# Rescheduled tail of the last chunk: branch-major second half, with end layers split by column tile between the Scalar and Vector engines

A Trainium2 kernel in raw Bass, reviewed for correctness before it was run.

## The reference

~~~python
import numpy as np
import jax
import jax.numpy as jnp
def _softmax(x, axis=-1):
    return jax.nn.softmax(x, axis=axis)
def _gelu(x):
    return jax.nn.gelu(x, approximate=True)
def _silu(x):
    return jax.nn.silu(x)
def _sigmoid(x):
    return jax.nn.sigmoid(x)
def _layernorm(x, axis=-1, eps=1e-05):
    m = jnp.mean(x, axis=axis, keepdims=True)
    v = jnp.var(x, axis=axis, keepdims=True)
    return (x - m) / jnp.sqrt(v + eps)
def _scatter_add(tgt, idx, src, axis=0):
    return tgt.at[idx].add(src)
def _segment_sum(src, seg, n):
    return jax.ops.segment_sum(src, seg, n)
kernel_name = 'mk_adj_resnorm_d1_adj_r2_ec4b5b'
def setup_inputs(seed: int=0):
    np.random.seed(seed)
    _w = jnp.asarray
    def _rec_inputs():
        import jax
        import jax.numpy as jnp
        _gk = jax.random.key(seed)
        x = -0.0005207 + 1.001 * jax.random.normal(jax.random.fold_in(_gk, 1), (4096, 128), jnp.float32)
        _a = jax.random.bernoulli(jax.random.fold_in(_gk, 2), 0.00195312, (4096, 4096))
        _a = jnp.logical_or(_a, jnp.swapaxes(_a, -1, -2))
        _a = jnp.logical_or(_a, jnp.eye(4096, dtype=bool))
        _af = _a.astype(jnp.float32)
        _af = _af * jax.random.uniform(jax.random.fold_in(_gk, 3), (4096, 4096), jnp.float32, 0.05, 1)
        adj = _af
        return (x, adj)
    x, adj = _rec_inputs()
    def _L0_gnn_setup():
        import jax, jax.numpy as jnp
        import numpy as np
        N = 4096
        D = 128
        L = 3
        def _cxin_conv(x, a, eps, W, b):
            ax = a @ x
            h = ax + (1.0 + eps[0]) * ax
            for i in range(L):
                h = jax.nn.relu(h @ W[i].T + b[i])
            return h
        key = jax.random.key(seed)
        ks = jax.random.split(key, 8)
        s = 1.0 / np.sqrt(D)
        return {'x1': jax.random.normal(ks[0], (N, D), jnp.float32), 'x2': jax.random.normal(ks[1], (N, D), jnp.float32), 'G1': jax.random.uniform(ks[2], (N, N), jnp.float32), 'G2': jax.random.uniform(ks[3], (N, N), jnp.float32), 'eps1': jnp.zeros((1,), jnp.float32), 'eps2': jnp.zeros((1,), jnp.float32), 'W1': jax.random.normal(ks[4], (L, D, D), jnp.float32) * s, 'b1': jnp.zeros((L, D), jnp.float32), 'W2': jax.random.normal(ks[5], (L, D, D), jnp.float32) * s, 'b2': jnp.zeros((L, D), jnp.float32), 'Wm': jax.random.normal(ks[6], (D, 2 * D), jnp.float32) * (1.0 / np.sqrt(2 * D)), 'bm': jnp.zeros((D,), jnp.float32)}
    _L0_gnn_all = _L0_gnn_setup()
    _L0_gnn_in = {k: v for k, v in _L0_gnn_all.items() if k in ('x2', 'eps1', 'eps2', 'W1', 'b1', 'W2', 'b2', 'Wm', 'bm')}
    del _L0_gnn_all
    return {'x': x, 'adj': adj, 'L0_gnn_x2': _L0_gnn_in['x2'], 'L0_gnn_eps1': _L0_gnn_in['eps1'], 'L0_gnn_eps2': _L0_gnn_in['eps2'], 'L0_gnn_W1': _L0_gnn_in['W1'], 'L0_gnn_b1': _L0_gnn_in['b1'], 'L0_gnn_W2': _L0_gnn_in['W2'], 'L0_gnn_b2': _L0_gnn_in['b2'], 'L0_gnn_Wm': _L0_gnn_in['Wm'], 'L0_gnn_bm': _L0_gnn_in['bm']}
def reference(x, adj, L0_gnn_x2, L0_gnn_eps1, L0_gnn_eps2, L0_gnn_W1, L0_gnn_b1, L0_gnn_W2, L0_gnn_b2, L0_gnn_Wm, L0_gnn_bm):
    import jax
    import jax.numpy as jnp
    def _L0_gnn_ref(x1, x2, G1, G2, eps1, eps2, W1, b1, W2, b2, Wm, bm):
        import jax, jax.numpy as jnp
        import numpy as np
        N = 4096
        D = 128
        L = 3
        def _cxin_conv(x, a, eps, W, b):
            ax = a @ x
            h = ax + (1.0 + eps[0]) * ax
            for i in range(L):
                h = jax.nn.relu(h @ W[i].T + b[i])
            return h
        out1 = _cxin_conv(x1, G1, eps1, W1, b1)
        out2 = _cxin_conv(x2, G2, eps2, W2, b2)
        merged = jnp.concatenate((out1, out2), axis=1)
        return merged @ Wm.T + bm
    x = _layernorm(x + _L0_gnn_ref(x, L0_gnn_x2, adj, adj, L0_gnn_eps1, L0_gnn_eps2, L0_gnn_W1, L0_gnn_b1, L0_gnn_W2, L0_gnn_b2, L0_gnn_Wm, L0_gnn_bm), axis=-1)
    return x
_drawn_inputs = setup_inputs
def setup_inputs(seed=0):
    import zlib
    import numpy as np
    out = dict(_drawn_inputs(seed))
    spreads = {'L0_gnn_b1': (0.0, 0.1), 'L0_gnn_b2': (0.0, 0.1), 'L0_gnn_bm': (0.0, 0.1)}
    factors = {}
    for name, (base, spread) in spreads.items():
        noise = np.random.default_rng([zlib.crc32(name.encode()), seed]).standard_normal(out[name].shape)
        drawn = base * np.exp(spread * noise) if base else spread * noise
        out[name] = jnp.asarray(drawn.astype(out[name].dtype))
    for name, factor in factors.items():
        out[name] = (out[name] * factor).astype(out[name].dtype)
    return out
~~~

## The kernel before

This version passed the check below.

~~~python
import concourse.bass as bass
from concourse import mybir
from contextlib import ExitStack
P = 128
def graph_layer_kernel(nc, xs, adj, eps, w1, b1, w2, b2, wm, bm, out):
    F32, F32R, BF16 = mybir.dt.float32, mybir.dt.float32r, mybir.dt.bfloat16
    ALU, ACT = mybir.AluOpType, mybir.ActivationFunctionType
    CHUNKS, GROUPS, _, _ = adj.shape
    _, N, D = xs.shape
    TILES = N // P
    GK = TILES // GROUPS
    CT = TILES // CHUNKS
    CW = CT * P
    HT = CT // 2
    HW = HT * P
    LAYERS = w1.shape[1]
    RAW, SPLIT = 4, 8
    LAST = CHUNKS - 1
    EPS = 1e-5
    WARM = 9
    out_tiles = out.rearrange("(p t) d -> p t d", p=P)
    out_chunks = out.rearrange("(p c t) d -> c p t d", p=P, t=CT)
    x_tiles = xs.rearrange("b (p t) d -> p b t d", p=P)
    ctx = ExitStack()
    with ctx:
        def sb(name, shape, dt=F32):
            return ctx.enter_context(nc.sbuf_tensor(name, shape, dt))
        def pb(name, shape):
            return ctx.enter_context(nc.psum_tensor(name, shape, F32))
        def sem(name):
            return ctx.enter_context(nc.semaphore(name))
        a_raw = sb("a_raw", [P, RAW, GK * CW])
        a_hi = sb("a_hi", [P, SPLIT, GK * CW], F32R)
        a_lo = sb("a_lo", [P, SPLIT, GK * CW], F32R)
        x_raw = sb("x_raw", [P, 2, TILES, D])
        x_hi = sb("x_hi", [P, 2, TILES, D], F32R)
        x_lo = sb("x_lo", [P, 2, TILES, D], F32R)
        w_raw = sb("w_raw", [P, 2 * LAYERS + 2, D])
        w_hi = sb("w_hi", [P, 2 * LAYERS, D], F32R)
        w_lo = sb("w_lo", [P, 2 * LAYERS, D], F32R)
        wm_parts = sb("wm_parts", [P, 2, 2, D], F32R)
        bias = sb("bias", [P, 2, LAYERS])
        eps_in = sb("eps_in", [P, 2])
        two_eps = sb("two_eps", [P, 2])
        bm_all = sb("bm_all", [P, D])
        var_eps = sb("var_eps", [P, 1])
        table_warm = sb("table_warm", [P, 1])
        pe_warm = sb("pe_warm", [P, CW], BF16)
        h = sb("h", [P, 2, CW])
        h_hi = sb("h_hi", [P, 2, CW], F32R)
        h_lo = sb("h_lo", [P, 2, CW], F32R)
        y = sb("y", [P, CT, D])
        y_out = sb("y_out", [P, CT, D])
        stats = sb("stats", [P, CT, 6])
        mean_var = sb("mean_var", [P, CT, 2])
        std = sb("std", [P, CT])
        rstd = sb("rstd", [P, CT])
        ps_ax = [pb(f"ps_ax{b}", [P, CW]) for b in range(2)]
        ps_z = [pb(f"ps_z{b}", [P, CW]) for b in range(2)]
        ps_m = pb("ps_m", [P, CT, 2, D])
        ps_ax_end = [pb(f"ps_ax_end{b}", [P, CW]) for b in range(2)]
        ps_m_end = ps_ax[0]
        x_landed = [sem(f"x_landed{g}") for g in range(GROUPS)]
        tile_landed = [sem(f"tile_landed{s}") for s in range(RAW * GK)]
        raw_landed = [sem(f"raw_landed{s}") for s in range(RAW)]
        w_landed = sem("w_landed")
        small_landed = sem("small_landed")
        bm_landed = sem("bm_landed")
        stored = sem("stored")
        last_stored = sem("last_stored")
        x_hi_ready = sem("x_hi_ready")
        x_lo_ready = sem("x_lo_ready")
        x_res_ready = sem("x_res_ready")
        w_hi_ready = sem("w_hi_ready")
        w_lo_ready = sem("w_lo_ready")
        const_ready = sem("const_ready")
        two_eps_ready = sem("two_eps_ready")
        pe_warm_ready = sem("pe_warm_ready")
        hi_ready = sem("hi_ready")
        lo_ready = sem("lo_ready")
        group_used = sem("group_used")
        ax_done = sem("ax_done")
        z_done = sem("z_done")
        h_ready = sem("h_ready")
        h_hi_ready = sem("h_hi_ready")
        h_lo_ready = sem("h_lo_ready")
        m_done = sem("m_done")
        y_hi_done = sem("y_hi_done")
        y_ready = sem("y_ready")
        stats_done = sem("stats_done")
        var_done = sem("var_done")
        std_done = sem("std_done")
        rstd_done = sem("rstd_done")
        y_out_ready = sem("y_out_ready")
        end_h_ready = [sem(f"end_h_ready{b}") for b in range(2)]
        end_z_done = [sem(f"end_z_done{b}") for b in range(2)]
        def split_count(c, g):
            return c * GROUPS + (TILES - GROUPS + g + 1)
        block = ctx.enter_context(nc.Block())
        @block.sync
        def _(sp):
            for g in range(GROUPS):
                tiles = slice(g * GK, (g + 1) * GK)
                sp.dma_start(x_raw[:, :, tiles, :], x_tiles[:, :, tiles, :]).then_inc(x_landed[g], 16)
                if g >= RAW:
                    sp.wait_ge(lo_ready, (g - RAW + 1) * GK)
                for k in range(GK):
                    sp.dma_start(a_raw[:, g % RAW, k * CW:(k + 1) * CW],
                                 adj[0, g, :, k * CW:(k + 1) * CW]).then_inc(tile_landed[g % RAW * GK + k], 16)
            with sp.Fori(1, LAST) as c:
                for g in range(GROUPS):
                    sp.wait_ge(lo_ready, split_count(c, g - RAW))
                    sp.dma_start(a_raw[:, g % RAW], adj[bass.ds(c, 1), g].rearrange("o p n -> p (o n)")).then_inc(raw_landed[g % RAW], 16)
            for g in range(GROUPS):
                sp.wait_ge(lo_ready, split_count(LAST, g - RAW))
                sp.dma_start(a_raw[:, g % RAW], adj[LAST, g]).then_inc(raw_landed[g % RAW], 16)
            for half in range(2):
                sp.wait_ge(y_out_ready, LAST + half + 1)
                tiles = slice(half * HT, (half + 1) * HT)
                sp.dma_start(out_chunks[LAST, :, tiles, :], y_out[:, tiles, :]).then_inc(last_stored, 16)
            sp.wait_ge(stored, 16 * LAST)
            sp.wait_ge(last_stored, 32)
        @block.gpsimd
        def _(pool):
            pool.wait_ge(x_hi_ready, 2)
            pool.dma_start(w_raw[:, 0:LAYERS], w1).then_inc(w_landed, 16)
            pool.dma_start(w_raw[:, LAYERS:2 * LAYERS], w2).then_inc(w_landed, 16)
            pool.dma_start(w_raw[:, 2 * LAYERS:], wm).then_inc(w_landed, 16)
            pool.dma_start(bias[:, 0], b1).then_inc(small_landed, 16)
            pool.dma_start(bias[:, 1], b2).then_inc(small_landed, 16)
            pool.dma_start(eps_in[:], eps[None, :].broadcast_to([P, 2])).then_inc(small_landed, 16)
            pool.dma_start(bm_all[:], bm[None, :].broadcast_to([P, D])).then_inc(bm_landed, 16)
            pool.wait_ge(bm_landed, 16)
            for c in range(CHUNKS):
                pool.wait_ge(x_lo_ready, (c + 1) * CT // GK)
                rows = x_raw[:, 0, c * CT:(c + 1) * CT, :]
                nc.gpsimd.tensor_tensor(rows, rows, bm_all[:, None, :].broadcast_to([P, CT, D]),
                                        ALU.add).then_inc(x_res_ready, 1)
            with pool.Fori(0, LAST) as c:
                pool.wait_ge(y_out_ready, c + 1)
                pool.dma_start(out_chunks[bass.ds(c, 1)].rearrange("o p t d -> p (o t d)"),
                               y_out[:].rearrange("p t d -> p (t d)")).then_inc(stored, 16)
        @block.scalar
        def _(act):
            def split_hi(c, g):
                act.wait_ge(raw_landed[g % RAW], (c * (GROUPS // RAW) + (g // RAW + 1 - GROUPS // RAW)) * 16)
                act.wait_ge(group_used, c * GROUPS + (g - SPLIT + 1))
                nc.scalar.activation(a_hi[:, g % SPLIT], a_raw[:, g % RAW], ACT.Copy).then_inc(hi_ready, 1)
            def ax_hi(s, last_group, w):
                for b in range(2):
                    if b == 0:
                        act.wait_ge(ax_done, s + 1)
                    else:
                        act.wait_ge(group_used, last_group)
                    nc.scalar.activation(h_hi[:, b, 0:w], ps_ax[b][:, 0:w], ACT.Copy,
                                         scale=two_eps[:, b:b + 1]).then_inc(h_hi_ready, 1)
            def relu(s, l, w):
                for b in range(2):
                    act.wait_ge(z_done, s * (2 * LAYERS) + (2 * l + b + 1))
                    nc.scalar.activation(h[:, b, 0:w], ps_z[b][:, 0:w], ACT.Relu,
                                         bias=bias[:, b, l:l + 1]).then_inc(h_ready, 1)
            def std_dev(s, tiles):
                act.wait_ge(var_done, s + 1)
                nc.scalar.activation(std[:, tiles], mean_var[:, tiles, 1], ACT.Sqrt,
                                     bias=var_eps[:]).then_inc(std_done, 1)
            act.wait_ge(const_ready, 1)
            nc.scalar.activation(table_warm[:], var_eps[:], ACT.Sqrt)
            for g in range(GROUPS):
                tiles = slice(g * GK, (g + 1) * GK)
                act.wait_ge(x_landed[g], 16)
                nc.scalar.activation(x_hi[:, :, tiles, :], x_raw[:, :, tiles, :], ACT.Copy).then_inc(x_hi_ready, 1)
                for k in range(GK):
                    act.wait_ge(tile_landed[g % RAW * GK + k], (g // RAW + 1) * 16)
                    if g >= SPLIT and k == 0:
                        act.wait_ge(group_used, g - SPLIT + 1)
                    cols = slice(k * CW, (k + 1) * CW)
                    nc.scalar.activation(a_hi[:, g % SPLIT, cols], a_raw[:, g % RAW, cols],
                                         ACT.Copy).then_inc(hi_ready, 1)
                if g == GROUPS - 2:
                    act.wait_ge(w_landed, 48)
                    nc.scalar.activation(w_hi[:], w_raw[:, 0:2 * LAYERS], ACT.Copy)
                    nc.scalar.activation(wm_parts[:, :, 0, :], w_raw[:, 2 * LAYERS:], ACT.Copy).then_inc(w_hi_ready, 1)
                    act.wait_ge(small_landed, 48)
                    act.wait_ge(two_eps_ready, 1)
            with act.Fori(1, LAST) as c:
                split_hi(c, 0)
                split_hi(c, 1)
                ax_hi(c - 1, c * GROUPS, CW)
                for l in range(LAYERS):
                    split_hi(c, 2 * l + 2)
                    split_hi(c, 2 * l + 3)
                    relu(c - 1, l, CW)
                for g in range(2 * LAYERS + 2, 2 * LAYERS + 7):
                    split_hi(c, g)
                std_dev(c - 1, slice(0, CT))
                for g in range(2 * LAYERS + 7, GROUPS):
                    split_hi(c, g)
            for half, (s, w) in enumerate(((LAST - 1, CW), (LAST, HW))):
                g = half * (GROUPS // 2)
                split_hi(LAST, g)
                split_hi(LAST, g + 1)
                if half == 1:
                    act.wait_ge(m_done, LAST)
                ax_hi(s, LAST * GROUPS + g, w)
                for l in range(LAYERS):
                    split_hi(LAST, g + 2 * l + 2)
                    split_hi(LAST, g + 2 * l + 3)
                    if half == 1 and l == 0:
                        std_dev(LAST - 1, slice(0, CT))
                    relu(s, l, w)
            act.wait_ge(ax_done, LAST + 2)
            nc.scalar.activation(h[:, 0, HW:], ps_ax_end[0][:, 0:HW], ACT.Copy,
                                 scale=two_eps[:, 0:1]).then_inc(end_h_ready[0], 1)
            std_dev(LAST, slice(0, HT))
            for l in range(LAYERS):
                act.wait_ge(end_z_done[0], l + 1)
                nc.scalar.activation(h[:, 0, HW:], ps_z[0][:, HW:], ACT.Relu,
                                     bias=bias[:, 0, l:l + 1]).then_inc(end_h_ready[0], 1)
            std_dev(LAST + 1, slice(HT, CT))
        @block.vector
        def _(dve):
            def split_lo(c, g):
                dve.wait_ge(hi_ready, split_count(c, g))
                nc.vector.tensor_tensor(a_lo[:, g % SPLIT], a_raw[:, g % RAW], a_hi[:, g % SPLIT].bitcast(F32),
                                        ALU.subtract).then_inc(lo_ready, 1)
            def ax_lo(s, w):
                for b in range(2):
                    dve.wait_ge(h_hi_ready, s * (2 * LAYERS + 2) + (b + 1))
                    nc.vector.scalar_tensor_tensor(out=h_lo[:, b, 0:w], in0=ps_ax[b][:, 0:w],
                                                   scalar=two_eps[:, b:b + 1], in1=h_hi[:, b, 0:w].bitcast(F32),
                                                   op0=ALU.mult, op1=ALU.subtract).then_inc(h_lo_ready, 1)
            def split_h(s, l, w):
                for b in range(2):
                    n = 2 * l + b + 1
                    dve.wait_ge(h_ready, s * (2 * LAYERS) + n)
                    nc.vector.tensor_copy(h_hi[:, b, 0:w], h[:, b, 0:w]).then_inc(h_hi_ready, 1)
                    dve.wait_ge(h_hi_ready, s * (2 * LAYERS + 2) + (2 + n))
                    nc.vector.tensor_tensor(h_lo[:, b, 0:w], h[:, b, 0:w], h_hi[:, b, 0:w].bitcast(F32),
                                            ALU.subtract).then_inc(h_lo_ready, 1)
            def norm_sum(s, rows, tiles):
                dve.wait_ge(m_done, s + 1)
                nc.vector.tensor_tensor(y[:, tiles, :], ps_m[:, tiles, 0, :], rows, ALU.add).then_inc(y_hi_done, 1)
                dve.wait_ge(y_hi_done, s + 1)
                nc.vector.tensor_tensor(y[:, tiles, :], ps_m[:, tiles, 1, :], y[:, tiles, :], ALU.add).then_inc(y_ready, 1)
            def norm_stats(s, tiles):
                dve.wait_ge(y_ready, s + 1)
                for t in range(tiles.start, tiles.stop):
                    last = nc.vector.bn_stats(stats[:, t, :], y[:, t, :])
                last.then_inc(stats_done, 1)
            def norm_var(tiles):
                for t in range(tiles.start, tiles.stop):
                    last = nc.vector.bn_aggr(mean_var[:, t, :], stats[:, t, :])
                last.then_inc(var_done, 1)
            def norm_apply(s, tiles):
                dve.wait_ge(std_done, s + 1)
                nc.vector.reciprocal(rstd[:, tiles], std[:, tiles]).then_inc(rstd_done, 1)
                dve.wait_ge(rstd_done, s + 1)
                for t in range(tiles.start, tiles.stop):
                    last = nc.vector.tensor_scalar(y_out[:, t, :], y[:, t, :], mean_var[:, t, 0:1], rstd[:, t:t + 1],
                                                   ALU.subtract, ALU.mult)
                last.then_inc(y_out_ready, 1)
            ALL, HALF, OTHER_HALF = slice(0, CT), slice(0, HT), slice(HT, CT)
            nc.vector.memset(pe_warm[:], 0.0).then_inc(pe_warm_ready, 1)
            nc.vector.memset(var_eps[:], EPS).then_inc(const_ready, 1)
            for g in range(GROUPS):
                tiles = slice(g * GK, (g + 1) * GK)
                dve.wait_ge(x_hi_ready, g + 1)
                nc.vector.tensor_tensor(x_lo[:, :, tiles, :], x_raw[:, :, tiles, :], x_hi[:, :, tiles, :].bitcast(F32),
                                        ALU.subtract).then_inc(x_lo_ready, 1)
                for k in range(GK):
                    dve.wait_ge(hi_ready, g * GK + k + 1)
                    cols = slice(k * CW, (k + 1) * CW)
                    nc.vector.tensor_tensor(a_lo[:, g % SPLIT, cols], a_raw[:, g % RAW, cols],
                                            a_hi[:, g % SPLIT, cols].bitcast(F32), ALU.subtract).then_inc(lo_ready, 1)
                if g == GROUPS - 2:
                    dve.wait_ge(w_hi_ready, 1)
                    nc.vector.tensor_tensor(w_lo[:], w_raw[:, 0:2 * LAYERS], w_hi[:].bitcast(F32), ALU.subtract)
                    nc.vector.tensor_tensor(wm_parts[:, :, 1, :], w_raw[:, 2 * LAYERS:],
                                            wm_parts[:, :, 0, :].bitcast(F32), ALU.subtract).then_inc(w_lo_ready, 1)
                if g == GROUPS - 3:
                    dve.wait_ge(small_landed, 48)
                    nc.vector.tensor_scalar(two_eps[:], eps_in[:], 1.0, 1.0, ALU.add, ALU.add).then_inc(two_eps_ready, 1)
            dve.wait_ge(two_eps_ready, 1)
            dve.wait_ge(x_res_ready, CHUNKS)
            with dve.Fori(1, LAST) as c:
                split_lo(c, 0)
                split_lo(c, 1)
                ax_lo(c - 1, CW)
                for l in range(LAYERS):
                    split_lo(c, 2 * l + 2)
                    split_lo(c, 2 * l + 3)
                    split_h(c - 1, l, CW)
                for g in range(2 * LAYERS + 2, 2 * LAYERS + 5):
                    split_lo(c, g)
                norm_sum(c - 1, x_raw[:, 0, bass.ds((c - 1) * CT, CT), :], ALL)
                norm_stats(c - 1, ALL)
                dve.wait_ge(stats_done, c)
                split_lo(c, 2 * LAYERS + 5)
                norm_var(ALL)
                split_lo(c, 2 * LAYERS + 6)
                norm_apply(c - 1, ALL)
                for g in range(2 * LAYERS + 7, GROUPS - 1):
                    split_lo(c, g)
                dve.wait_ge(stored, c * 16)
                split_lo(c, GROUPS - 1)
            for half, (s, w) in enumerate(((LAST - 1, CW), (LAST, HW))):
                g = half * (GROUPS // 2)
                split_lo(LAST, g)
                split_lo(LAST, g + 1)
                ax_lo(s, w)
                for l in range(LAYERS):
                    split_lo(LAST, g + 2 * l + 2)
                    split_lo(LAST, g + 2 * l + 3)
                    if half == 1 and l == 0:
                        norm_sum(LAST - 1, x_raw[:, 0, (LAST - 1) * CT:LAST * CT, :], ALL)
                        norm_stats(LAST - 1, ALL)
                        dve.wait_ge(stats_done, LAST)
                        norm_var(ALL)
                    split_h(s, l, w)
                    if half == 1 and l == 0:
                        norm_apply(LAST - 1, ALL)
            norm_sum(LAST, x_raw[:, 0, LAST * CT:LAST * CT + HT, :], HALF)
            norm_stats(LAST, HALF)
            dve.wait_ge(stats_done, LAST + 1)
            norm_var(HALF)
            dve.wait_ge(group_used, CHUNKS * GROUPS)
            nc.vector.tensor_scalar(h[:, 1, HW:], ps_ax_end[1][:, 0:HW], two_eps[:, 1:2], None,
                                    ALU.mult).then_inc(end_h_ready[1], 1)
            dve.wait_ge(stored, LAST * 16)
            norm_apply(LAST, HALF)
            for l in range(LAYERS):
                dve.wait_ge(end_z_done[1], l + 1)
                nc.vector.tensor_scalar(h[:, 1, HW:], ps_z[1][:, HW:], bias[:, 1, l:l + 1], 0.0,
                                        ALU.add, ALU.max).then_inc(end_h_ready[1], 1)
            dve.wait_ge(m_done, LAST + 2)
            nc.vector.tensor_tensor(y[:, OTHER_HALF, :], ps_m_end[:, 0:HW].rearrange("p (t d) -> p t d", d=D),
                                    x_raw[:, 0, LAST * CT + HT:, :], ALU.add).then_inc(y_ready, 1)
            norm_stats(LAST + 1, OTHER_HALF)
            dve.wait_ge(stats_done, LAST + 2)
            norm_var(OTHER_HALF)
            norm_apply(LAST + 1, OTHER_HALF)
        @block.tensor
        def _(pe):
            def matmul3(dst, w_parts, m_parts, start, stop):
                (wh, wl), (mh, ml) = w_parts, m_parts
                nc.tensor.matmul(dst, wh, mh, start=start, stop=False)
                nc.tensor.matmul(dst, wl, mh, start=False, stop=False)
                return nc.tensor.matmul(dst, wh, ml, start=False, stop=stop)
            def adj_branch(ps, b, g, t0, tiles, w):
                for k in range(tiles):
                    t = t0 + k
                    cols = slice(k * w, (k + 1) * w)
                    last = matmul3(ps[b][:, 0:w], (x_hi[:, b, t, :], x_lo[:, b, t, :]),
                                   (a_hi[:, g % SPLIT, cols], a_lo[:, g % SPLIT, cols]), t == 0, t == TILES - 1)
                return last
            def adj_pair(c, l, between=None):
                halves = isinstance(c, int) and c == LAST
                tiles, w = (2 * GK, HW) if halves else (GK, CW)
                in_half = GROUPS // 2 if halves else GROUPS
                ps = ps_ax_end if halves and 2 * l >= in_half else ps_ax
                for b in range(2):
                    if l == 0:
                        pe.wait_ge(h_lo_ready, (c - 1) * (2 * LAYERS + 2) + (b + 1))
                    for g in (2 * l, 2 * l + 1):
                        if b == 0:
                            pe.wait_ge(lo_ready, split_count(c, g))
                        last = adj_branch(ps, b, g, g % in_half * tiles, tiles, w)
                        if b == 1:
                            last.then_inc(group_used, 1)
                        elif g % in_half == in_half - 1:
                            last.then_inc(ax_done, 1)
                    if b == 0 and between:
                        between()
            def layer(s, l, w):
                for b in range(2):
                    pe.wait_ge(h_lo_ready, s * (2 * LAYERS + 2) + (2 * l + b + 1))
                    i = b * LAYERS + l
                    matmul3(ps_z[b][:, 0:w], (w_hi[:, i, :], w_lo[:, i, :]), (h_hi[:, b, 0:w], h_lo[:, b, 0:w]),
                            True, True).then_inc(z_done, 1)
            def merge(s, tiles):
                pe.wait_ge(h_lo_ready, s * (2 * LAYERS + 2) + (2 * LAYERS + 2))
                for t in range(tiles):
                    cols = slice(t * P, (t + 1) * P)
                    dst = ps_m[:, t].rearrange("p a d -> p (a d)")
                    for b in range(2):
                        wm_b = wm_parts[:, b].rearrange("p a d -> p (a d)")
                        nc.tensor.matmul(dst, h_hi[:, b, cols], wm_b, start=b == 0, stop=False)
                        last = nc.tensor.matmul(dst, h_lo[:, b, cols], wm_b, start=False, stop=b == 1)
                last.then_inc(m_done, 1)
            PAIRS = GROUPS // 2
            pe.wait_ge(pe_warm_ready, 1)
            for _ in range(WARM):
                nc.tensor.matmul(ps_z[0][:], pe_warm[:, 0:P], pe_warm[:], start=True, stop=True)
            for t in range(TILES - 2 * GK):
                g, k = divmod(t, GK)
                cols = slice(k * CW, (k + 1) * CW)
                hi, lo = a_hi[:, g % SPLIT, cols], a_lo[:, g % SPLIT, cols]
                if k == 0:
                    pe.wait_ge(x_lo_ready, g + 1)
                pe.wait_ge(hi_ready, t + 1)
                for b in range(2):
                    nc.tensor.matmul(ps_ax[b][:], x_hi[:, b, t, :], hi, start=t == 0, stop=False)
                    nc.tensor.matmul(ps_ax[b][:], x_lo[:, b, t, :], hi, start=False, stop=False)
                pe.wait_ge(lo_ready, t + 1)
                for b in range(2):
                    last = nc.tensor.matmul(ps_ax[b][:], x_hi[:, b, t, :], lo, start=False, stop=False)
                if k == GK - 1:
                    last.then_inc(group_used, 1)
            pe.wait_ge(x_lo_ready, GROUPS)
            pe.wait_ge(lo_ready, TILES)
            for b in range(2):
                for g in (GROUPS - 2, GROUPS - 1):
                    last = adj_branch(ps_ax, b, g, g * GK, GK, CW)
                    if b == 1:
                        last.then_inc(group_used, 1)
                if b == 0:
                    last.then_inc(ax_done, 1)
            pe.wait_ge(w_lo_ready, 1)
            with pe.Fori(1, LAST) as c:
                adj_pair(c, 0)
                for l in range(LAYERS):
                    layer(c - 1, l, CW)
                    adj_pair(c, l + 1)
                merge(c - 1, CT)
                for l in range(LAYERS + 1, PAIRS):
                    adj_pair(c, l)
            for l in range(LAYERS):
                adj_pair(LAST, l)
                layer(LAST - 1, l, CW)
            adj_pair(LAST, LAYERS)
            merge(LAST - 1, CT)
            for l in range(LAYERS):
                adj_pair(LAST, PAIRS // 2 + l)
                layer(LAST, l, HW)
            adj_pair(LAST, PAIRS - 1, between=lambda: merge(LAST, HT))
            for l in range(LAYERS):
                for b in range(2):
                    pe.wait_ge(end_h_ready[b], l + 1)
                    nc.tensor.matmul(ps_z[b][:, HW:], w_raw[:, b * LAYERS + l, :], h[:, b, HW:],
                                     start=True, stop=True).then_inc(end_z_done[b], 1)
            for b in range(2):
                pe.wait_ge(end_h_ready[b], LAYERS + 1)
                for t in range(HT):
                    cols = slice(HW + t * P, HW + (t + 1) * P)
                    last = nc.tensor.matmul(ps_m_end[:, t * D:(t + 1) * D], h[:, b, cols], w_raw[:, 2 * LAYERS + b, :],
                                            start=b == 0 and t == 0, stop=b == 1 and t == HT - 1)
            last.then_inc(m_done, 1)
def kernel(x, adj, L0_gnn_x2, L0_gnn_eps1, L0_gnn_eps2, L0_gnn_W1, L0_gnn_b1, L0_gnn_W2, L0_gnn_b2, L0_gnn_Wm,
           L0_gnn_bm):
    import numpy as np
    import concourse.bacc as bacc
    from concourse.bass_utils import run_bass_kernel_spmd
    n, d = x.shape
    tiles, chunk_tiles, groups = n // P, 4, 16
    chunks, group_tiles, half_tiles = tiles // chunk_tiles, tiles // groups, chunk_tiles // 2
    by_tile = np.asarray(adj).reshape(P, chunks, chunk_tiles, P, tiles).transpose(1, 4, 3, 2, 0)
    blocks = np.empty((chunks, groups, P, group_tiles * chunk_tiles * P), adj.dtype)
    blocks[:-1] = (by_tile[:-1].reshape(chunks - 1, groups, group_tiles, P, chunk_tiles, P)
                   .transpose(0, 1, 3, 2, 4, 5).reshape(blocks[:-1].shape))
    blocks[-1] = (by_tile[-1].reshape(groups // 2, 2 * group_tiles, P, 2, half_tiles, P)
                  .transpose(3, 0, 2, 1, 4, 5).reshape(blocks[-1].shape))
    layers = lambda w: np.asarray(w).transpose(2, 0, 1)
    arrays = {
        "xs": np.stack([np.asarray(x), np.asarray(L0_gnn_x2)]),
        "adj": blocks,
        "eps": np.concatenate([np.asarray(L0_gnn_eps1), np.asarray(L0_gnn_eps2)]),
        "w1": layers(L0_gnn_W1),
        "b1": np.asarray(L0_gnn_b1).T,
        "w2": layers(L0_gnn_W2),
        "b2": np.asarray(L0_gnn_b2).T,
        "wm": np.asarray(L0_gnn_Wm).reshape(d, 2, d).transpose(2, 1, 0),
        "bm": np.asarray(L0_gnn_bm),
    }
    arrays = {f"in_{k}": np.ascontiguousarray(v) for k, v in arrays.items()}
    nc = bacc.Bacc("TRN2", target_bir_lowering=False, num_devices=1)
    args = [nc.dram_tensor(k, v.shape, mybir.dt.from_np(v.dtype), kind="ExternalInput").ap() for k, v in arrays.items()]
    out = nc.dram_tensor("out", (n, d), mybir.dt.float32, kind="ExternalOutput").ap()
    graph_layer_kernel(nc, *args, out)
    r = run_bass_kernel_spmd(nc, [arrays], core_ids=[0])
    return r.results[0]["out"]
~~~

## The change

The last chunk's second half now runs all of branch 0's adjacency products first and all of branch 1's after them. Branch 0's three dense layers can then hide under branch 1's adjacency matmuls. Each end layer is cut into two 128-column tiles: the Scalar engine handles tile 0 through `ps_z[0]` and the Vector engine handles tile 1 through `ps_z[1]`, each with its own pair of semaphores. The final merge accumulates per branch into `ps_m_end`, so only branch 1's layers and its merge stay exposed at the end.

~~~diff
--- before.py
+++ after.py
@@ -91,10 +91,13 @@
         var_done = sem("var_done")
         std_done = sem("std_done")
         rstd_done = sem("rstd_done")
         y_out_ready = sem("y_out_ready")
-        end_h_ready = [sem(f"end_h_ready{b}") for b in range(2)]
-        end_z_done = [sem(f"end_z_done{b}") for b in range(2)]
+        end_ax_ready = sem("end_ax_ready")
+        end_h_ready = [sem(f"end_h_ready{u}") for u in range(HT)]
+        end_z_done = [sem(f"end_z_done{u}") for u in range(HT)]
+        def end_cols(u):
+            return slice(HW + u * P, HW + (u + 1) * P)
         def split_count(c, g):
             return c * GROUPS + (TILES - GROUPS + g + 1)
         block = ctx.enter_context(nc.Block())
         @block.sync
@@ -194,29 +197,32 @@
                     split_hi(c, g)
                 std_dev(c - 1, slice(0, CT))
                 for g in range(2 * LAYERS + 7, GROUPS):
                     split_hi(c, g)
-            for half, (s, w) in enumerate(((LAST - 1, CW), (LAST, HW))):
-                g = half * (GROUPS // 2)
+            split_hi(LAST, 0)
+            split_hi(LAST, 1)
+            ax_hi(LAST - 1, LAST * GROUPS, CW)
+            for l in range(LAYERS):
+                split_hi(LAST, 2 * l + 2)
+                split_hi(LAST, 2 * l + 3)
+                relu(LAST - 1, l, CW)
+            for g in range(2 * LAYERS + 2, GROUPS - 2):
                 split_hi(LAST, g)
-                split_hi(LAST, g + 1)
-                if half == 1:
-                    act.wait_ge(m_done, LAST)
-                ax_hi(s, LAST * GROUPS + g, w)
+            act.wait_ge(m_done, LAST)
+            ax_hi(LAST, LAST * GROUPS + GROUPS // 2, HW)
+            split_hi(LAST, GROUPS - 2)
+            split_hi(LAST, GROUPS - 1)
+            relu(LAST, 0, HW)
+            std_dev(LAST - 1, slice(0, CT))
+            for l in range(1, LAYERS):
+                relu(LAST, l, HW)
+            for b in range(2):
+                if b == 0:
+                    std_dev(LAST, slice(0, HT))
                 for l in range(LAYERS):
-                    split_hi(LAST, g + 2 * l + 2)
-                    split_hi(LAST, g + 2 * l + 3)
-                    if half == 1 and l == 0:
-                        std_dev(LAST - 1, slice(0, CT))
-                    relu(s, l, w)
-            act.wait_ge(ax_done, LAST + 2)
-            nc.scalar.activation(h[:, 0, HW:], ps_ax_end[0][:, 0:HW], ACT.Copy,
-                                 scale=two_eps[:, 0:1]).then_inc(end_h_ready[0], 1)
-            std_dev(LAST, slice(0, HT))
-            for l in range(LAYERS):
-                act.wait_ge(end_z_done[0], l + 1)
-                nc.scalar.activation(h[:, 0, HW:], ps_z[0][:, HW:], ACT.Relu,
-                                     bias=bias[:, 0, l:l + 1]).then_inc(end_h_ready[0], 1)
+                    act.wait_ge(end_z_done[0], b * LAYERS + l + 1)
+                    nc.scalar.activation(h[:, b, end_cols(0)], ps_z[0][:, 0:P], ACT.Relu,
+                                         bias=bias[:, b, l:l + 1]).then_inc(end_h_ready[0], 1)
             std_dev(LAST + 1, slice(HT, CT))
         @block.vector
         def _(dve):
             def split_lo(c, g):
@@ -302,37 +308,44 @@
                 for g in range(2 * LAYERS + 7, GROUPS - 1):
                     split_lo(c, g)
                 dve.wait_ge(stored, c * 16)
                 split_lo(c, GROUPS - 1)
-            for half, (s, w) in enumerate(((LAST - 1, CW), (LAST, HW))):
-                g = half * (GROUPS // 2)
+            split_lo(LAST, 0)
+            split_lo(LAST, 1)
+            ax_lo(LAST - 1, CW)
+            for l in range(LAYERS):
+                split_lo(LAST, 2 * l + 2)
+                split_lo(LAST, 2 * l + 3)
+                split_h(LAST - 1, l, CW)
+            for g in range(2 * LAYERS + 2, GROUPS - 2):
                 split_lo(LAST, g)
-                split_lo(LAST, g + 1)
-                ax_lo(s, w)
+            ax_lo(LAST, HW)
+            split_lo(LAST, GROUPS - 2)
+            split_lo(LAST, GROUPS - 1)
+            split_h(LAST, 0, HW)
+            norm_sum(LAST - 1, x_raw[:, 0, (LAST - 1) * CT:LAST * CT, :], ALL)
+            norm_stats(LAST - 1, ALL)
+            dve.wait_ge(stats_done, LAST)
+            norm_var(ALL)
+            split_h(LAST, 1, HW)
+            norm_apply(LAST - 1, ALL)
+            split_h(LAST, 2, HW)
+            for b in range(2):
+                dve.wait_ge(ax_done, LAST + 2 + b)
+                nc.vector.tensor_scalar(h[:, b, HW:], ps_ax_end[b][:, 0:HW], two_eps[:, b:b + 1], None,
+                                        ALU.mult).then_inc(end_ax_ready, 1)
                 for l in range(LAYERS):
-                    split_lo(LAST, g + 2 * l + 2)
-                    split_lo(LAST, g + 2 * l + 3)
-                    if half == 1 and l == 0:
-                        norm_sum(LAST - 1, x_raw[:, 0, (LAST - 1) * CT:LAST * CT, :], ALL)
-                        norm_stats(LAST - 1, ALL)
-                        dve.wait_ge(stats_done, LAST)
-                        norm_var(ALL)
-                    split_h(s, l, w)
-                    if half == 1 and l == 0:
-                        norm_apply(LAST - 1, ALL)
-            norm_sum(LAST, x_raw[:, 0, LAST * CT:LAST * CT + HT, :], HALF)
-            norm_stats(LAST, HALF)
-            dve.wait_ge(stats_done, LAST + 1)
-            norm_var(HALF)
-            dve.wait_ge(group_used, CHUNKS * GROUPS)
-            nc.vector.tensor_scalar(h[:, 1, HW:], ps_ax_end[1][:, 0:HW], two_eps[:, 1:2], None,
-                                    ALU.mult).then_inc(end_h_ready[1], 1)
-            dve.wait_ge(stored, LAST * 16)
-            norm_apply(LAST, HALF)
-            for l in range(LAYERS):
-                dve.wait_ge(end_z_done[1], l + 1)
-                nc.vector.tensor_scalar(h[:, 1, HW:], ps_z[1][:, HW:], bias[:, 1, l:l + 1], 0.0,
-                                        ALU.add, ALU.max).then_inc(end_h_ready[1], 1)
+                    if b == 0 and l == 0:
+                        norm_sum(LAST, x_raw[:, 0, LAST * CT:LAST * CT + HT, :], HALF)
+                        norm_stats(LAST, HALF)
+                        dve.wait_ge(stats_done, LAST + 1)
+                        norm_var(HALF)
+                    if b == 0 and l == 1:
+                        dve.wait_ge(stored, LAST * 16)
+                        norm_apply(LAST, HALF)
+                    dve.wait_ge(end_z_done[1], b * LAYERS + l + 1)
+                    nc.vector.tensor_scalar(h[:, b, end_cols(1)], ps_z[1][:, 0:P], bias[:, b, l:l + 1], 0.0,
+                                            ALU.add, ALU.max).then_inc(end_h_ready[1], 1)
             dve.wait_ge(m_done, LAST + 2)
             nc.vector.tensor_tensor(y[:, OTHER_HALF, :], ps_m_end[:, 0:HW].rearrange("p (t d) -> p t d", d=D),
                                     x_raw[:, 0, LAST * CT + HT:, :], ALU.add).then_inc(y_ready, 1)
             norm_stats(LAST + 1, OTHER_HALF)
@@ -352,26 +365,23 @@
                     cols = slice(k * w, (k + 1) * w)
                     last = matmul3(ps[b][:, 0:w], (x_hi[:, b, t, :], x_lo[:, b, t, :]),
                                    (a_hi[:, g % SPLIT, cols], a_lo[:, g % SPLIT, cols]), t == 0, t == TILES - 1)
                 return last
-            def adj_pair(c, l, between=None):
+            def adj_pair(c, l):
                 halves = isinstance(c, int) and c == LAST
                 tiles, w = (2 * GK, HW) if halves else (GK, CW)
-                in_half = GROUPS // 2 if halves else GROUPS
-                ps = ps_ax_end if halves and 2 * l >= in_half else ps_ax
+                groups = GROUPS // 2 if halves else GROUPS
                 for b in range(2):
                     if l == 0:
                         pe.wait_ge(h_lo_ready, (c - 1) * (2 * LAYERS + 2) + (b + 1))
                     for g in (2 * l, 2 * l + 1):
                         if b == 0:
                             pe.wait_ge(lo_ready, split_count(c, g))
-                        last = adj_branch(ps, b, g, g % in_half * tiles, tiles, w)
+                        last = adj_branch(ps_ax, b, g, g * tiles, tiles, w)
                         if b == 1:
                             last.then_inc(group_used, 1)
-                        elif g % in_half == in_half - 1:
+                        elif g == groups - 1:
                             last.then_inc(ax_done, 1)
-                    if b == 0 and between:
-                        between()
             def layer(s, l, w):
                 for b in range(2):
                     pe.wait_ge(h_lo_ready, s * (2 * LAYERS + 2) + (2 * l + b + 1))
                     i = b * LAYERS + l
@@ -428,24 +438,44 @@
                 adj_pair(LAST, l)
                 layer(LAST - 1, l, CW)
             adj_pair(LAST, LAYERS)
             merge(LAST - 1, CT)
+            def end_layer(b, l):
+                for u in range(HT):
+                    if l == 0:
+                        pe.wait_ge(end_ax_ready, b + 1)
+                    else:
+                        pe.wait_ge(end_h_ready[u], b * LAYERS + l)
+                    nc.tensor.matmul(ps_z[u][:, 0:P], w_raw[:, b * LAYERS + l, :], h[:, b, end_cols(u)],
+                                     start=True, stop=True).then_inc(end_z_done[u], 1)
+            def end_merge(b):
+                for u in range(HT):
+                    pe.wait_ge(end_h_ready[u], (b + 1) * LAYERS)
+                    last = nc.tensor.matmul(ps_m_end[:, u * D:(u + 1) * D], h[:, b, end_cols(u)],
+                                            w_raw[:, 2 * LAYERS + b, :], start=b == 0 and u == 0,
+                                            stop=b == 1 and u == HT - 1)
+                return last
+            half_pairs = [(g, g + 1) for g in range(GROUPS // 2, GROUPS, 2)]
+            for l, pair in enumerate(half_pairs):
+                for g in pair:
+                    pe.wait_ge(lo_ready, split_count(LAST, g))
+                    last = adj_branch(ps_ax_end, 0, g, (g - GROUPS // 2) * 2 * GK, 2 * GK, HW)
+                if l < LAYERS:
+                    layer(LAST, l, HW)
+                else:
+                    last.then_inc(ax_done, 1)
+                    merge(LAST, HT)
+            for l, pair in enumerate(half_pairs):
+                for g in pair:
+                    last = adj_branch(ps_ax_end, 1, g, (g - GROUPS // 2) * 2 * GK, 2 * GK, HW)
+                if l < LAYERS:
+                    end_layer(0, l)
+                else:
+                    last.then_inc(ax_done, 1)
+            end_merge(0)
             for l in range(LAYERS):
-                adj_pair(LAST, PAIRS // 2 + l)
-                layer(LAST, l, HW)
-            adj_pair(LAST, PAIRS - 1, between=lambda: merge(LAST, HT))
-            for l in range(LAYERS):
-                for b in range(2):
-                    pe.wait_ge(end_h_ready[b], l + 1)
-                    nc.tensor.matmul(ps_z[b][:, HW:], w_raw[:, b * LAYERS + l, :], h[:, b, HW:],
-                                     start=True, stop=True).then_inc(end_z_done[b], 1)
-            for b in range(2):
-                pe.wait_ge(end_h_ready[b], LAYERS + 1)
-                for t in range(HT):
-                    cols = slice(HW + t * P, HW + (t + 1) * P)
-                    last = nc.tensor.matmul(ps_m_end[:, t * D:(t + 1) * D], h[:, b, cols], w_raw[:, 2 * LAYERS + b, :],
-                                            start=b == 0 and t == 0, stop=b == 1 and t == HT - 1)
-            last.then_inc(m_done, 1)
+                end_layer(1, l)
+            end_merge(1).then_inc(m_done, 1)
 def kernel(x, adj, L0_gnn_x2, L0_gnn_eps1, L0_gnn_eps2, L0_gnn_W1, L0_gnn_b1, L0_gnn_W2, L0_gnn_b2, L0_gnn_Wm,
            L0_gnn_bm):
     import numpy as np
     import concourse.bacc as bacc
~~~

## The check

The check is the build for the chip, then a run in the instruction-level simulator with its race detector on. The run must end, and the outputs must be finite and agree with the reference within bounds. The ways it can end:

A. it passes
B. a data race: two accesses to the same memory (SBUF, PSUM or DRAM) that nothing orders, a PSUM bank conflict among them
C. a semaphore race: a wait that different increments can meet, or an increment or clear that is not ordered with a wait and can change what the wait sees
D. deadlock or hang: instructions wait on each other for ever, whether the build finds the cycle, the simulator stops, or the run times out
E. NaN or inf turns up in an output or on the way
F. wrong values: finite, but they differ from the reference by more than the check allows
G. a read of memory that was never written or still holds another tile's data, or an access out of bounds
H. the build refuses the kernel: no space, an operand or instruction that the hardware rules do not allow, or a check of the builder such as low-precision accumulation
I. the chip stops the program with an error

## The review, before the run

Sizes: CHUNKS 8, GROUPS 16, GK 2, CT 4, HT 2, HW 256, LAYERS 3, SPLIT 8, LAST 7. `split_count(7, g)` is 129+g.

**Split slots, the largest risk.** Groups 8..15 are now read twice, in two separate passes, and no longer raise `group_used`. They fill all eight slots of `a_hi`/`a_lo`, and no split follows group 15, so nothing overwrites them before the branch 1 pass. `group_used` ends at 7·16+8 = 120. The largest remaining waits are `split_hi(LAST, 15)` at 112+8 = 120 and `ax_hi(LAST, LAST * GROUPS + GROUPS // 2, HW)` at 120. The old wait for `CHUNKS * GROUPS` is gone. Branch 1 has no `lo_ready` waits, but the branch 0 pass already waited for every group on the same engine.

**`ax_done`.** It is 7 after chunk 6, 8 at group 7 of the last chunk, 9 after the branch 0 half and 10 after branch 1. ACT waits for 8. DVE waits for `LAST + 2 + b`, which is 9 and 10. Matches.

**`m_done`.** Merges 0..6 give 7, `merge(LAST, HT)` gives 8 and `end_merge(1)` gives 9. Waits are at 7, 8 and 9.

**`end_h_ready[u]`, `end_z_done[u]`.** Each counts to 6 and has a single producer engine. PE waits `b * LAYERS + l` for l of 1 and 2, and `(b + 1) * LAYERS` in `end_merge`. The readers wait `b * LAYERS + l + 1`. `end_ax_ready` reaches 2, with waits at 1 and 2.

**`ps_z` reuse in columns 0:128.** This is the most delicate spot, because the old code used columns HW onward.
- The last `relu(LAST, 2)` reads raise `h_ready`. DVE's `split_h(LAST, 2, HW)` waits for that and raises `h_lo_ready` to 64. PE's `merge(LAST, HT)` waits for 64 before any `end_layer`.
- Between end layers, `end_h_ready[u]` shows the reader has finished.
- Between branches, `end_merge(0)` waits for 3 on both tiles before `end_layer(1, 0)`.
- ACT reads only bank `ps_z[0]` and DVE only `ps_z[1]` while PE may write the other, so there is no bank collision.

**`ps_ax_end[b]`.** DVE reads a bank after its closing matmul raised `ax_done`, and PE does not write it again.

**`ps_m_end` is `ps_ax[0]`.** The ACT and DVE reads of `ps_ax[0]` precede `h_lo_ready` 57, which `layer(LAST, 0, HW)` waits for. Only the first matmul has `start`. Tile u=1 finds cleared bits and overwrites, and branch 1 accumulates. No other group uses that bank in between. This rests on the Trainium skill's PSUM page: a first-matmul flag clears the bits of the whole bank.

**`h[:, b, HW:]`.** The chunk 6 reads are ordered by `h_lo_ready`, `m_done`, `ax_hi` and `h_hi_ready`. DVE writes both tiles, and PE waits for `end_ax_ready`. Tile 0 is rewritten by ACT only after `end_z_done[0]`, and tile 1 by DVE after `end_z_done[1]`. First-half columns 0:256 are disjoint.

**`h_hi`/`h_lo`.** `act.wait_ge(m_done, LAST)` still guards `ax_hi(LAST)` against `merge(LAST - 1)`.

**Deadlock walk.**
- Splits 8..13 need `group_used` 118 at most, which comes from `adj_pair(LAST, 2)`. All `relu(LAST - 1)` calls precede them on ACT.
- Layer 0 of the half needs `ax_lo`, which DVE places after split 13. Splits 14 and 15 need only earlier splits and 120.
- `std_dev(LAST - 1)` needs `norm_var(ALL)`, which precedes `split_h(LAST, 1, HW)`.
- `std_dev(LAST)` needs `var_done` 8, which DVE raises before its first `end_z_done[1]` wait.
- `stored` 112 follows `norm_apply(LAST - 1, ALL)`.
- DVE's wait for `ax_done` 10 follows its three branch 0 relus, which PE needs for `end_layer(0, 2)`. No cycle.

**Norm buffers.** `norm_sum(LAST)` waits for `m_done` 8, after the chunk 6 normalization on DVE. `merge(LAST)` overwrites `ps_m` only after `split_h(LAST, 2, HW)`, behind `norm_sum(LAST - 1)`. `y_out` is guarded by `stored`. `y_ready`, `stats_done`, `var_done`, `std_done` and `rstd_done` all end at 9.

**Numerics and operands.** The end layers still use fp32 `w_raw` and `h`, with the same weight and bias indices. The PSUM count stays at eight banks, with one more semaphore.

Least trust: the `ps_z` handover from `relu(LAST, 2)` to `end_layer(0, 0)`, which is ordered only transitively.

Chances: A 91%, B 3%, C 1%, D 2%, E 0.5%, F 1%, G 0.5%, H 0.5%, I 0.5%.
Forecast: A.

## The result

The version passed the check.

## An earlier try

An earlier version of this change failed with a data race:

~~~text
PsumBankConflict: PSUM bank conflict (core 0): Activation READ(ps_ax_end0) and the earlier DVE READ(ps_ax_end0) both use PSUM bank 6, partitions 0-31, and nothing orders them: the earlier instruction is DVE instruction #383 and engine Activation is only synchronized with DVE instructions through #373. Two engines may not access one 2048-byte PSUM bank within the same 32-partition quadrant at the same time, reads included and whether or not their bytes overlap (here partitions 0-127 on DVE and 0-127 on Activation): the bank is one single-ported RAM per partition and the hardware does not arbitrate. On trn2 the NEFF runs to completion and NRT reports TRAINIUM_NC_ERROR_TYPE_PSUM_COLLISION (NRT_EXEC_COMPLETED_WITH_ERR, code 1004), a colliding read can return corrupted data and a colliding Activation or DVE write is mostly dropped; measured for every pairing of a PE write, an Activation read or write and a DVE read or write in one block, clean across quadrants and across banks. Order the two with a semaphore wait, or put them on different banks. (neuron-cc's scheduler fences such pairs, in a pass concourse does not run; Tile serializes the accesses to each PSUM bank.)
[cut]
~~~

From that version to this one:

~~~diff
--- before.py
+++ after.py
@@ -92,6 +92,7 @@
         std_done = sem("std_done")
         rstd_done = sem("rstd_done")
         y_out_ready = sem("y_out_ready")
+        end_ax_ready = sem("end_ax_ready")
         end_h_ready = [sem(f"end_h_ready{u}") for u in range(HT)]
         end_z_done = [sem(f"end_z_done{u}") for u in range(HT)]
         def end_cols(u):
@@ -215,14 +216,11 @@
             for l in range(1, LAYERS):
                 relu(LAST, l, HW)
             for b in range(2):
-                act.wait_ge(ax_done, LAST + 2 + b)
-                nc.scalar.activation(h[:, b, end_cols(0)], ps_ax_end[b][:, 0:P], ACT.Copy,
-                                     scale=two_eps[:, b:b + 1]).then_inc(end_h_ready[0], 1)
                 if b == 0:
                     std_dev(LAST, slice(0, HT))
                 for l in range(LAYERS):
                     act.wait_ge(end_z_done[0], b * LAYERS + l + 1)
-                    nc.scalar.activation(h[:, b, end_cols(0)], ps_z[b][:, end_cols(0)], ACT.Relu,
+                    nc.scalar.activation(h[:, b, end_cols(0)], ps_z[0][:, 0:P], ACT.Relu,
                                          bias=bias[:, b, l:l + 1]).then_inc(end_h_ready[0], 1)
             std_dev(LAST + 1, slice(HT, CT))
         @block.vector
@@ -333,8 +331,8 @@
             split_h(LAST, 2, HW)
             for b in range(2):
                 dve.wait_ge(ax_done, LAST + 2 + b)
-                nc.vector.tensor_scalar(h[:, b, end_cols(1)], ps_ax_end[b][:, P:2 * P], two_eps[:, b:b + 1], None,
-                                        ALU.mult).then_inc(end_h_ready[1], 1)
+                nc.vector.tensor_scalar(h[:, b, HW:], ps_ax_end[b][:, 0:HW], two_eps[:, b:b + 1], None,
+                                        ALU.mult).then_inc(end_ax_ready, 1)
                 for l in range(LAYERS):
                     if b == 0 and l == 0:
                         norm_sum(LAST, x_raw[:, 0, LAST * CT:LAST * CT + HT, :], HALF)
@@ -345,7 +343,7 @@
                         dve.wait_ge(stored, LAST * 16)
                         norm_apply(LAST, HALF)
                     dve.wait_ge(end_z_done[1], b * LAYERS + l + 1)
-                    nc.vector.tensor_scalar(h[:, b, end_cols(1)], ps_z[b][:, end_cols(1)], bias[:, b, l:l + 1], 0.0,
+                    nc.vector.tensor_scalar(h[:, b, end_cols(1)], ps_z[1][:, 0:P], bias[:, b, l:l + 1], 0.0,
                                             ALU.add, ALU.max).then_inc(end_h_ready[1], 1)
             dve.wait_ge(m_done, LAST + 2)
             nc.vector.tensor_tensor(y[:, OTHER_HALF, :], ps_m_end[:, 0:HW].rearrange("p (t d) -> p t d", d=D),
@@ -443,12 +441,15 @@
             merge(LAST - 1, CT)
             def end_layer(b, l):
                 for u in range(HT):
-                    pe.wait_ge(end_h_ready[u], b * (LAYERS + 1) + l + 1)
-                    nc.tensor.matmul(ps_z[b][:, end_cols(u)], w_raw[:, b * LAYERS + l, :], h[:, b, end_cols(u)],
+                    if l == 0:
+                        pe.wait_ge(end_ax_ready, b + 1)
+                    else:
+                        pe.wait_ge(end_h_ready[u], b * LAYERS + l)
+                    nc.tensor.matmul(ps_z[u][:, 0:P], w_raw[:, b * LAYERS + l, :], h[:, b, end_cols(u)],
                                      start=True, stop=True).then_inc(end_z_done[u], 1)
             def end_merge(b):
                 for u in range(HT):
-                    pe.wait_ge(end_h_ready[u], (b + 1) * (LAYERS + 1))
+                    pe.wait_ge(end_h_ready[u], (b + 1) * LAYERS)
                     last = nc.tensor.matmul(ps_m_end[:, u * D:(u + 1) * D], h[:, b, end_cols(u)],
                                             w_raw[:, 2 * LAYERS + b, :], start=b == 0 and u == 0,
                                             stop=b == 1 and u == HT - 1)
~~~

## Which parts matter

Each of these was run through the same check:

- the change without its part at lines 198 to 218 (from `for half, (s, w) in enumerate(((LAST - 1, CW), (LAST, HW))):`) of the kernel before: deadlocked ("DeadlockException: Deadlock detected! / simulate(): machine quiescent with 55 timeline(s) still parked — deadlock: /   core 0 I-1001: parked on DeviceAcquire { device: Engine { engine: DVE, component: WAIT_STAGE }, role: OTHER, parts: DeviceParts { mask: 65535, mode: 0 } }")
- the change without its part at lines 306 to 334 (from `for half, (s, w) in enumerate(((LAST - 1, CW), (LAST, HW))):`) of the kernel before: deadlocked ("DeadlockException: Deadlock detected! / simulate(): machine quiescent with 48 timeline(s) still parked — deadlock: /   core 0 I-1070: parked on SemWait { wait: SyncWait { sync_type: semaphore, id: 143, ant_name: Some("group_used"), wait_mode: sem_ge_imm, wait_value: Some(128), wait_reg: None }, receive_overhead_ns: 7 }")
- the change without its part at lines 432 to 447 (from `for l in range(LAYERS):`) of the kernel before: was refused by the build ("IndexError: index 32 for dimension 2 is out of range [0, 32) for [128, 2, 32, 128]. Note bass does not support negative indexing. /   line 355, in graph_layer_kernel: @block.tensor /   line 443, in _: adj_pair(LAST, PAIRS // 2 + l)")

## Why

The place that failed before is the pair of banks `ps_ax_end`, which ACT and DVE both read in the earlier try. The earlier try decides what matters there. In it, ACT and DVE both waited for `ax_done` at `LAST + 2 + b`, and then each read its own 128 columns of `ps_ax_end[b]`. Nothing ordered the two reads, and the tool reported a bank conflict on `ps_ax_end0`. Disjoint columns did not help, because the rule goes by bank and quadrant and also covers read against read.

In this version one DVE instruction reads all of `ps_ax_end[b][:, 0:HW]` and raises `end_ax_ready`. ACT no longer touches that bank. PE waits with `pe.wait_ge(end_ax_ready, b + 1)`.

The earlier try also held both column tiles of a branch in one bank, `ps_z[b][:, end_cols(u)]`, with ACT draining one tile and DVE the other. Now `ps_z[u][:, 0:P]` gives each reader its own bank. Whether the `ps_z[b]` form would also have been reported is not shown: it was not run on its own, and the printed report stops at `ps_ax_end0`.

Columns 0:128 of `ps_z` were read just before by `relu(LAST, 2, HW)`, and there ACT reads both banks. `h_ready` carries this to `split_h(LAST, 2, HW)`, which raises `h_lo_ready` to 7·8+8 = 64. `merge(LAST, HT)` waits for 64, and every `end_layer` stands after it on PE. Between branches, `end_merge(0)` waits for `end_h_ready[u]` at 3 on both tiles. `end_layer(1, 0)` itself waits only for `end_ax_ready`, so placing it before `end_merge(0)` would lose the order with ACT's last branch 0 read of `ps_z[0]` (not run).

`group_used` now stops at 7·16+8 = 120, because the second half no longer raises it. The run that kept the old DVE part shows what a forgotten wait costs. It parked on `group_used` with wait value 128, which is the old line `dve.wait_ge(group_used, CHUNKS * GROUPS)`. In the new code the largest waits, `split_hi(LAST, 15)` and `ax_hi(LAST, ...)`, ask for 120. Groups 8 to 15 fill all eight split slots and no later split overwrites them, so the second pass still finds them in place.

The orders of splits and norms on ACT and DVE must not wait on each other in a cycle, and the run with the old ACT part deadlocked. By code order, the old ACT runs `split_hi(LAST, 11)`, then `std_dev(LAST - 1, ...)`, which waits for `var_done` 7, and only later split 12. The new DVE runs `split_lo(LAST, 12)`, which waits for `hi_ready` 141, before the `norm_var(ALL)` that raises `var_done` to 7. ACT has supplied 140, so each waits for the other. The printed message names only the DVE wait stage, so this walk comes from the code. In the new ACT, split 15 and `relu(LAST, 0, HW)` stand before `std_dev(LAST - 1, ...)`, which matches DVE.

The run that kept the old PE tail was refused with index 32. The new `adj_pair` uses `g * tiles` without wrapping, and 8·4 = 32. This shows only that the two PE edits belong together. It says nothing about the new PE order.

In `ps_m_end` only the first matmul has `start`. Per the Trainium skill's page "PSUM — Partial Sum Buffer", that flag clears the written-bits of the whole bank in the quadrants written. Tile 1 of branch 0 therefore overwrites, and branch 1 adds. A `start` on every tile would drop a partial sum (not run).

The evidence does not settle whether the new schedule is faster, nor how much slack each order has.

## On a chip

The pass shows that the simulator's race detector found no unordered bank accesses; it does not show the speed of the tail or how close the outputs come on silicon, and nothing shown covers either. The accumulation in `ps_m_end` rests on the bank-wide clearing that the Trainium skill's page "PSUM — Partial Sum Buffer" reports as measured on trn2.

## The review in hindsight

The forecast was right. The step that carried it was "ACT reads only bank `ps_z[0]` and DVE only `ps_z[1]`", together with the transitive chain through `h_lo_ready` 64. That is the kind of ownership whose absence broke the earlier try.

Three points were thin. For `ps_ax_end[b]` the review checked only PE against DVE ("PE does not write it again"). It never said that ACT stays off the bank, yet a second reader was the collision reported for the earlier try. The removed ACT read of `ps_ax_end[0]` in the diff would have closed this point.

The deadlock walk does not name the `a_raw` ring. SP loads group g only after `lo_ready` reaches `split_count(LAST, g - RAW)`. For group 13 that is 138, raised by `split_lo(LAST, 9)`, which stands before `ax_lo(LAST, HW)` on DVE; groups 14 and 15 need 139 and 140, from splits 10 and 11, which stand there too, so these loads close no cycle.

The remark that PE needs three branch 0 relus for `end_layer(0, 2)` is off by one: that layer waits for 2, and `end_merge(0)` waits for 3.

## What to carry to other kernels

When work on one PSUM tile is divided between two engines, check that any two accesses by different engines to one bank and quadrant are ordered, or move them to different banks; disjoint columns of one bank still conflict when nothing orders the accesses, reads against reads included. When a schedule stops raising a counter, find every wait on that counter and compare the largest value with the new final count. When splits and norms move on one engine, walk the partner engine's order again, since a mix of old and new order can close a cycle.
